# A change to a kernel

A Trainium2 kernel in Tile for eight cores. Each change is traced through the code before it is run; then its result is given, and at the end why.

## The reference

~~~python
import numpy as np
import jax
import jax.numpy as jnp
def _softmax(x, axis=-1):
    return jax.nn.softmax(x, axis=axis)
def _gelu(x):
    return jax.nn.gelu(x, approximate=True)
def _silu(x):
    return jax.nn.silu(x)
def _sigmoid(x):
    return jax.nn.sigmoid(x)
def _layernorm(x, axis=-1, eps=1e-05):
    m = jnp.mean(x, axis=axis, keepdims=True)
    v = jnp.var(x, axis=axis, keepdims=True)
    return (x - m) / jnp.sqrt(v + eps)
def _scatter_add(tgt, idx, src, axis=0):
    return tgt.at[idx].add(src)
def _segment_sum(src, seg, n):
    return jax.ops.segment_sum(src, seg, n)
kernel_name = 'mk_adaln_d1_jaxref_r8_ee359a'
def setup_float32(seed: int=0):
    np.random.seed(seed)
    _w = jnp.asarray
    def _L0_attn_setup():
        import jax, jax.numpy as jnp
        import numpy as np
        HIDDEN = 512
        NHQ = 32
        NHKV = 8
        HEAD_DIM = HIDDEN // NHQ
        THETA = 10000.0
        def _rope(x, theta_base):
            b, h, s, d = x.shape
            inv_freq = 1.0 / theta_base ** (jnp.arange(0, d, 2, dtype=jnp.float32)[:d // 2] / d)
            freqs = jnp.arange(s, dtype=jnp.float32)[:, None] * inv_freq[None, :]
            cos = jnp.cos(freqs).astype(x.dtype)
            sin = jnp.sin(freqs).astype(x.dtype)
            x1, x2 = (x[..., :d // 2], x[..., d // 2:])
            return jnp.concatenate([x1 * cos - x2 * sin, x2 * cos + x1 * sin], axis=-1)
        key = jax.random.key(0)
        ks = jax.random.split(key, 5)
        std = 1.0 / np.sqrt(HIDDEN)
        x = jax.random.normal(ks[0], (2, 256, HIDDEN), dtype=jnp.float32)
        Wq = jax.random.normal(ks[1], (HIDDEN, HIDDEN), dtype=jnp.float32) * std
        Wk = jax.random.normal(ks[2], (HIDDEN, NHKV * HEAD_DIM), dtype=jnp.float32) * std
        Wv = jax.random.normal(ks[3], (HIDDEN, NHKV * HEAD_DIM), dtype=jnp.float32) * std
        Wo = jax.random.normal(ks[4], (HIDDEN, HIDDEN), dtype=jnp.float32) * std
        return {'x': x, 'Wq': Wq, 'Wk': Wk, 'Wv': Wv, 'Wo': Wo}
    _L0_attn_in = _L0_attn_setup()
    def _L0_ffn_setup():
        import jax, jax.numpy as jnp
        import numpy as np
        M = 512
        K = 512
        def _make_2to4_mask(key, shape):
            scores = jax.random.normal(key, shape)
            g = scores.reshape(shape[0], shape[1] // 4, 4)
            rank = jnp.argsort(jnp.argsort(-jnp.abs(g), axis=-1), axis=-1)
            return (rank < 2).reshape(shape).astype(jnp.float32)
        key = jax.random.key(0)
        k_x, k_w12, k_b12, k_w3, k_b3, k_m = jax.random.split(key, 6)
        x = jax.random.normal(k_x, (4, 256, K), dtype=jnp.float32)
        w12_dense = jax.random.normal(k_w12, (2 * M, K), dtype=jnp.float32) * (1.0 / np.sqrt(K))
        mask12 = _make_2to4_mask(k_m, (2 * M, K))
        w12 = w12_dense * mask12
        b12 = jax.random.normal(k_b12, (2 * M,), dtype=jnp.float32) * 0.01
        w3 = jax.random.normal(k_w3, (M, M), dtype=jnp.float32) * (1.0 / np.sqrt(M))
        b3 = jax.random.normal(k_b3, (M,), dtype=jnp.float32) * 0.01
        return {'x': x, 'w12': w12, 'b12': b12, 'w3': w3, 'b3': b3}
    _L0_ffn_in = _L0_ffn_setup()
    _L0_c = _w((lambda *s: np.random.randn(*s).astype(np.float32) * 0.05)(4, 512))
    _L0_wmod = _w((lambda *s: np.random.randn(*s).astype(np.float32) * 0.05)(512, 6 * 512) * 512 ** (-0.5))
    _d = {'L0_attn_x': _L0_attn_in['x'], 'L0_attn_Wq': _L0_attn_in['Wq'], 'L0_attn_Wk': _L0_attn_in['Wk'], 'L0_attn_Wv': _L0_attn_in['Wv'], 'L0_attn_Wo': _L0_attn_in['Wo'], 'L0_ffn_w12': _L0_ffn_in['w12'], 'L0_ffn_b12': _L0_ffn_in['b12'], 'L0_ffn_w3': _L0_ffn_in['w3'], 'L0_ffn_b3': _L0_ffn_in['b3'], 'L0_c': _L0_c, 'L0_wmod': _L0_wmod}
    _x0 = _d['L0_attn_x']
    _d['L0_attn_x'] = jax.random.normal(jax.random.fold_in(jax.random.key(0), 1), (4, 256, 512), dtype=_x0.dtype)
    del _x0
    return _d
def reference_float32(L0_attn_x, L0_attn_Wq, L0_attn_Wk, L0_attn_Wv, L0_attn_Wo, L0_ffn_w12, L0_ffn_b12, L0_ffn_w3, L0_ffn_b3, L0_c, L0_wmod):
    def _L0_attn_ref(x, Wq, Wk, Wv, Wo):
        import jax, jax.numpy as jnp
        import numpy as np
        HIDDEN = 512
        NHQ = 32
        NHKV = 8
        HEAD_DIM = HIDDEN // NHQ
        THETA = 10000.0
        def _rope(x, theta_base):
            b, h, s, d = x.shape
            inv_freq = 1.0 / theta_base ** (jnp.arange(0, d, 2, dtype=jnp.float32)[:d // 2] / d)
            freqs = jnp.arange(s, dtype=jnp.float32)[:, None] * inv_freq[None, :]
            cos = jnp.cos(freqs).astype(x.dtype)
            sin = jnp.sin(freqs).astype(x.dtype)
            x1, x2 = (x[..., :d // 2], x[..., d // 2:])
            return jnp.concatenate([x1 * cos - x2 * sin, x2 * cos + x1 * sin], axis=-1)
        b, s, _ = x.shape
        q_per_kv = NHQ // NHKV
        q = (x @ Wq).reshape(b, s, NHQ, HEAD_DIM).transpose(0, 2, 1, 3)
        k = (x @ Wk).reshape(b, s, NHKV, HEAD_DIM).transpose(0, 2, 1, 3)
        v = (x @ Wv).reshape(b, s, NHKV, HEAD_DIM).transpose(0, 2, 1, 3)
        q = _rope(q, THETA)
        k = _rope(k, THETA)
        qg = q.reshape(b, NHKV, q_per_kv, s, HEAD_DIM)
        scores = jnp.einsum('bkgqd,bkmd->bkgqm', qg, k) / np.sqrt(HEAD_DIM)
        causal = jnp.tril(jnp.ones((s, s), dtype=bool))
        scores = jnp.where(causal, scores, -jnp.inf)
        attn = jax.nn.softmax(scores, axis=-1)
        out = jnp.einsum('bkgqm,bkmd->bkgqd', attn, v)
        out = out.reshape(b, NHQ, s, HEAD_DIM).transpose(0, 2, 1, 3).reshape(b, s, HIDDEN)
        return out @ Wo
    def _L0_ffn_ref(x, w12, b12, w3, b3):
        import jax, jax.numpy as jnp
        import numpy as np
        M = 512
        K = 512
        def _make_2to4_mask(key, shape):
            scores = jax.random.normal(key, shape)
            g = scores.reshape(shape[0], shape[1] // 4, 4)
            rank = jnp.argsort(jnp.argsort(-jnp.abs(g), axis=-1), axis=-1)
            return (rank < 2).reshape(shape).astype(jnp.float32)
        x12 = jnp.einsum('bsk,mk->bsm', x, w12) + b12
        x1, x2 = jnp.split(x12, 2, axis=-1)
        x4 = jax.nn.silu(x1) * x2
        return jnp.einsum('bsm,nm->bsn', x4, w3) + b3
    x = L0_attn_x
    mod = (_silu(L0_c) @ L0_wmod).reshape(L0_c.shape[0], 6, 1, -1)
    sa, ca, ga, sb, cb, gb = (mod[:, 0], mod[:, 1], mod[:, 2], mod[:, 3], mod[:, 4], mod[:, 5])
    ga = (2 * (ga >= 0) - 1) * jnp.maximum(jnp.abs(ga), 0.25)
    gb = (2 * (gb >= 0) - 1) * jnp.maximum(jnp.abs(gb), 0.25)
    h = _layernorm(x, axis=-1) * (1 + ca) + sa
    x = x + ga * _L0_attn_ref(h, L0_attn_Wq, L0_attn_Wk, L0_attn_Wv, L0_attn_Wo)
    h = _layernorm(x, axis=-1) * (1 + cb) + sb
    x = x + gb * _L0_ffn_ref(h, L0_ffn_w12, L0_ffn_b12, L0_ffn_w3, L0_ffn_b3)
    return x
_drawn_inputs = setup_float32
def setup_float32(seed=0):
    import zlib
    import numpy as np
    out = dict(_drawn_inputs(seed))
    spreads = {}
    factors = {'L0_ffn_b12': 31.453, 'L0_ffn_b3': 23.24}
    for name, (base, spread) in spreads.items():
        noise = np.random.default_rng([zlib.crc32(name.encode()), seed]).standard_normal(out[name].shape)
        drawn = base * np.exp(spread * noise) if base else spread * noise
        out[name] = jnp.asarray(drawn.astype(out[name].dtype))
    for name, factor in factors.items():
        out[name] = (out[name] * factor).astype(out[name].dtype)
    return out
def setup_inputs():
    return {k: jnp.asarray(v).astype(jnp.bfloat16) for k, v in setup_float32(0).items()}
def reference(**inputs):
    out = reference_float32(**{k: v.astype(jnp.float32) for k, v in inputs.items()})
    return jax.tree.map(lambda v: v.astype(jnp.bfloat16), out)
~~~

## The kernel

This version passes the check below.

~~~python
import numpy as np
import ml_dtypes
import concourse.bass as bass
from concourse import mybir
from concourse.libnrt import (
    TRN2_NUM_CORES_PER_NODE,
    PhysicalAddress,
    get_dma_mask_from_physical,
    logical_to_physical_core_id,
)
A = mybir.ActivationFunctionType
O = mybir.AluOpType
BF = mybir.dt.bfloat16
F32 = mybir.dt.float32
CORES = ("core_a", "core_b", "hbm")
GROUPS = [list(range(8))]
def input_shard_spec():
    return {
        "L0_attn_x": (("core_a", "core_b"), None, None),
        "L0_ffn_w12": (CORES, None),
        "L0_ffn_w3": (CORES, None),
        "L0_wmod": (None, CORES),
    }
def _consts():
    inv = 1.0 / 10000.0 ** (np.arange(0, 16, 2) / 16.0)
    rot = np.zeros((128, 128), np.float32)
    for j in range(4):
        b = 32 * j
        for r in range(8):
            for a, c in ((r, r), (r + 24, r), (r + 8, r + 8), (r + 16, r + 8),
                         (r + 8, r + 16), (r + 16, r + 16), (r, r + 24), (r + 24, r + 24)):
                rot[b + a, b + c] = 1.0
    perm = np.zeros((2, 128, 256), np.float32)
    rest = np.zeros((2, 128, 256 + 128 + 128), np.float32)
    for h in range(2):
        order = [np.arange(64) + 64 * blk for blk in (h, 1 - h, 3 - h, 2 + h)]
        t0 = np.concatenate(order[:2])
        t1 = np.concatenate(order[2:])
        tok = np.concatenate([t0, t1])
        ang = tok[None, :] * inv[:, None]
        cos, sin = np.cos(ang), np.sin(ang)
        rest[h, :, 0:256] = np.tile(np.concatenate([cos, cos, sin, -sin], 0), (4, 1))
        for k, t in enumerate((t0, t1)):
            perm[h, t - 128 * k, 128 * k + np.arange(128)] = 1.0
            rest[h, :, 256 + 64 * k:320 + 64 * k] = t[:, None] <= t[None, :64]
        rest[h, :, 384:512] = rot
    return perm.astype(ml_dtypes.bfloat16), rest.astype(ml_dtypes.bfloat16)
def kernel(tc, ins, outs):
    E = mybir.EngineType
    with (
        tc.sbuf_pool(name="sb", bufs=1) as sb,
        tc.psum_pool(name="ps", bufs=1) as ps,
        tc.manual_schedule(engines={E.PE, E.Activation, E.DVE, E.Pool, E.SP}),
    ):
        _body(tc, ins, outs, sb, ps)
def _body(tc, ins, outs, sb, ps):
    nc = tc.nc
    E = mybir.EngineType
    pe, dve, act, pool, sp = nc.tensor, nc.vector, nc.scalar, nc.gpsimd, nc.sync
    ins = {k: v[tuple(slice(None) for _ in v.shape)] for k, v in ins.items()}
    x, out = ins["L0_attn_x"], outs[0][:, :, :]
    cperm, crest = _consts()
    cperm = nc.inline_tensor(cperm, name="adaln_perm")
    crest = nc.inline_tensor(crest, name="adaln_rest")
    def T(name, shape, dt=BF, **kw):
        return sb.tile(shape, dt, name=name, **kw)
    def S(name, dt=F32):
        return ps.tile([128, 2, 512 if dt is F32 else 1024], dt, tag="S", bufs=3, name=name)
    def OB(name, shape, dt=F32):
        return ps.tile(list(shape), dt, tag="o", bufs=2, name=name)
    ones = T("ones", [128, 512])
    nhalf = T("nhalf", [128, 1], F32)
    vA = T("vA", [128, 2, 8, 17])
    ident = T("ident", [128, 128])
    sel = T("sel", [8, 8, 128])
    c16 = T("c16", [16, 128])
    wm = T("wm", [128, 4, 384])
    xt = [T(f"x{k}", [128, 512]) for k in range(2)]
    pmt = T("pmt", [128, 256])
    cst = T("cst", [128, 512])
    wk = T("wk", [128, 4, 128])
    wv = T("wv", [128, 4, 128])
    wq = [T(f"wq{s}", [128, 4, 256]) for s in range(2)]
    wo = T("wo", [128, 4, 512])
    w12s = T("w12s", [128, 512])
    w3s = T("w3s", [64, 512])
    b12 = T("b12", [1, 1024])
    b3 = T("b3", [1, 512])
    kp = "(c p) f -> p c f"
    wmd = ins["L0_wmod"].rearrange(kp, p=128)
    wqd = ins["L0_attn_Wq"].rearrange(kp, p=128)
    act.dma_start(out=xt[0][:], in_=x[0, 0:128, :])
    act.preload_act_table(A.Exp)
    sp.dma_start(out=c16[:], in_=ins["L0_c"].rearrange("b (c p) -> (b c) p", p=128))
    sp.dma_start(out=wm[:, 0:2], in_=wmd[:, 0:2])
    sp.dma_start(out=xt[1][:], in_=x[0, 128:256, :])
    sp.dma_start(out=wm[:, 2:4], in_=wmd[:, 2:4])
    pid = act.partition_id()
    h01 = pid % 2
    act.dma_start(out=pmt[:], in_=cperm[bass.ds(h01, 1), :, :].rearrange("o p f -> (o p) f"))
    sp.dma_start(out=wk[:], in_=ins["L0_attn_Wk"].rearrange(kp, p=128))
    sp.dma_start(out=wq[0][:], in_=wqd[:, :, 0:256])
    rope = cst[:, 0:256]
    mask = [cst[:, 256:320], cst[:, 320:384]]
    rotP = cst[:, 384:512]
    perm = [pmt[:, 0:128], pmt[:, 128:256]]
    dve.memset(ones[:], 1.0)
    pool.affine_select(out=ident[:], in_=ones[:, 0:128], pattern=[[-1, 128]], compare_op=O.is_equal,
                       fill=0.0, base=0, channel_multiplier=1)
    pool.memset(nhalf[:], -0.5)
    pool.memset(vA[:], 1.0)
    pool.tensor_copy(sel[:], ident[0:8, 0:8].unsqueeze(2).to_broadcast([8, 8, 128]))
    phT = S("phT", BF)
    early = S("early")
    def warm(n, cols=512):
        for _ in range(n):
            pe.matmul(early[:, 0, 0:cols], ones[:, 0:128], ones[:, 0:cols], start=True, stop=True)
    warm(4)
    th = T("th", [16, 128], F32)
    sc16 = T("sc16", [16, 128])
    sct = T("sct", [128, 4, 4])
    act.activation(th[:], c16[:], A.Tanh, scale=0.5)
    dve.scalar_tensor_tensor(sc16[:], th[:], 1.0, c16[:], op0=O.add, op1=O.mult)
    pct = OB("pct", (128, 16), BF)
    pe.transpose(pct[:], sc16[:], ident[0:16, 0:16])
    dve.tensor_copy(sct[:], pct[:].rearrange("p (b c) -> p c b", b=4))
    warm(4)
    mv = [T(f"mv{k}", [128, 2], F32) for k in range(3)]
    rs = [T(f"rs{k}", [128, 1], F32) for k in range(3)]
    hn = [T(f"hn{k}", [128, 512]) for k in range(2)]
    def stats(k, srcs):
        st = T(f"st{k}", [128, len(srcs), 6], F32)
        for i, src in enumerate(srcs):
            dve.bn_stats(st[:, i, :], src)
        dve.bn_aggr(mv[k][:], st[:].rearrange("p n s -> p (n s)"))
        dve.tensor_scalar(mv[k][:, 1:2], mv[k][:, 1:2], 1e-5, None, op0=O.add)
        pool.tensor_tensor(rs[k][:], mv[k][:, 1:2], nhalf[:], op=O.pow)
    stats(0, [xt[0][:]])
    stats(1, [xt[1][:]])
    pm = OB("pm", (128, 3, 4))
    for j in range(3):
        for k in range(4):
            pe.matmul(pm[:, j, :], wm[:, k, 128 * j:128 * (j + 1)], sct[:, k, :], start=k == 0, stop=k == 3)
    msend = T("msend", [128, 8, 3], F32)
    for h in range(2):
        act.activation(msend[:].rearrange("p (b h) j -> p b h j", h=2)[:, :, h, :],
                       pm[:].rearrange("p j b -> p b j"), A.Copy, scale=0.5)
    act.dma_start(out=cst[:], in_=crest[bass.ds(h01, 1), :, :].rearrange("o p f -> (o p) f"))
    act.copy(w12s[0:1, 0:1], msend[0:1, 0, 0:1])
    sp.dma_start(out=w12s[:], in_=ins["L0_ffn_w12"])
    sp.dma_start(out=w3s[:], in_=ins["L0_ffn_w3"])
    sp.dma_start(out=wv[:], in_=ins["L0_attn_Wv"].rearrange(kp, p=128))
    sp.dma_start(out=wq[1][:], in_=wqd[:, :, 256:512])
    sp.dma_start(out=wo[:], in_=ins["L0_attn_Wo"].rearrange(kp, p=128))
    sp.dma_start(out=b12[:], in_=ins["L0_ffn_b12"].unsqueeze(0))
    sp.dma_start(out=b3[:], in_=ins["L0_ffn_b3"].unsqueeze(0))
    modr = T("modr", [128, 8, 3], F32)
    with tc.collective(replica_groups=GROUPS, shared_outs=[modr[:]], sems=1) as cc:
        (recv,) = cc.sems
        inc = cc.remote_dma_broadcast_einops(modr[:], msend[:], remote_sem=recv, rearrange="R p S f -> S p R f")
        cc.wait_inc(recv, inc, acquire=[modr[:]])
    mod = modr[:].rearrange("p r j -> p (r j)")
    sa, ca, ga, sb_, cb, gb = (mod[:, 4 * i:4 * i + 4] for i in range(6))
    wk2 = T("wk2", [128, 4, 8, 2, 16])
    wq2 = T("wq2", [128, 4, 2, 4, 4, 2, 16])
    wk5 = wk[:].rearrange("p c (g d) -> p c g d", g=8)
    wq6 = [w[:].rearrange("p c (j i d) -> p c i j d", j=4, i=4) for w in wq]
    wkd = wk2[:].rearrange("p c (s j) a d -> p c s (j a d)", s=2)
    wqd_ = wq2[:].rearrange("p c s i j a d -> p c s i (j a d)")
    def dupq(eng, c, s):
        eng.tensor_copy(wq2[:, c, s], wq6[s][:, c].unsqueeze(3).to_broadcast([128, 4, 4, 2, 16]))
    phv = phT[:].rearrange("p b (f t) -> p b f t", f=4)
    phf = [phv[:, f // 2, f % 2, :] for f in range(4)]
    warm(4)
    for k in range(2):
        dve.tensor_scalar(hn[k][:], xt[k][:], mv[k][:, 0:1], rs[k][:, 0:1], op0=O.subtract, op1=O.mult)
        for f in range(4):
            pe.transpose(phf[f][:, 128 * k:128 * (k + 1)], hn[k][:, 128 * f:128 * (f + 1)], perm[k])
        if k == 0:
            dve.tensor_copy(wk2[:], wk5.unsqueeze(3).to_broadcast([128, 4, 8, 2, 16]))
            warm(2)
    warm(3)
    ca1 = T("ca1", [128, 4], F32)
    hT = T("hT", [128, 4, 256])
    dve.tensor_scalar(ca1[:], ca, 1.0, None, op0=O.add)
    for f in (0, 2, 1, 3):
        if f >= 2:
            act.activation(hT[:, f, :], phf[f], A.Identity, scale=ca1[:, f:f + 1], bias=sa[:, f:f + 1])
        else:
            dve.tensor_scalar(hT[:, f, :], phf[f], ca1[:, f:f + 1], sa[:, f:f + 1], op0=O.mult, op1=O.add)
    dupq(pool, 1, 0)
    dupq(dve, 0, 0)
    dupq(dve, 2, 0)
    dupq(dve, 3, 0)
    kcs = T("kcs", [128, 2, 256])
    krT = T("krT", [128, 2, 256])
    qT = [T(f"qT{s}", [128, 4, 128]) for s in range(2)]
    qown = hT[:].rearrange("p c (k t) -> p c k t", k=2)[:, :, :, 0:64]
    rq = rope.rearrange("p (k t) -> p k t", k=2)[:, :, 0:64].unsqueeze(1).to_broadcast([128, 2, 2, 64])
    pk = [None, None]
    pq = [None, None]
    forder = (0, 2, 1, 3)
    def k_mm(s):
        pk[s] = OB("pk", (128, 256))
        for n, c in enumerate(forder):
            pe.matmul(pk[s][:], wkd[:, c, s], hT[:, c, :], start=n == 0, stop=n == 3)
    def k_rope(s):
        dve.tensor_tensor(kcs[:, s, :], pk[s][:], rope, op=O.mult)
    def k_rot(s):
        pr = OB("pr", (128, 256))
        pe.matmul(pr[:], rotP, kcs[:, s, :], start=True, stop=True)
        act.copy(krT[:, s, :], pr[:])
    def qslice(s, i):
        return pq[s][:, i // 2, 128 * (i % 2):128 * (i % 2) + 128]
    def q_mm(s, rng):
        if pq[s] is None:
            pq[s] = S("pq")
        for i in rng:
            for n, c in enumerate(forder):
                pe.matmul(qslice(s, i).rearrange("p (k t) -> p k t", k=2), wqd_[:, c, s, i], qown[:, c],
                          start=n == 0, stop=n == 3)
    def q_rope(s, b):
        dve.tensor_tensor(qT[s][:, 2 * b:2 * b + 2, :].rearrange("p i (k t) -> p i k t", k=2),
                          pq[s][:, b, 0:256].rearrange("p (i k t) -> p i k t", i=2, k=2), rq, op=O.mult)
    k_mm(0)
    k_rope(0)
    q_mm(0, (0, 1))
    k_rot(0)
    q_rope(0, 0)
    q_mm(0, (2, 3))
    q_rope(0, 1)
    pw = OB("pw", (128, 768), BF)
    for c in range(4):
        pe.transpose(pw[:, 128 * c:128 * (c + 1)], w12s[:, 128 * c:128 * (c + 1)], ident[:])
    for c in range(4):
        pe.transpose(pw[:, 512 + 64 * c:512 + 64 * (c + 1)], w3s[:, 128 * c:128 * (c + 1)], ident[0:64, 0:64])
    wsend = T("wsend", [128, 768])
    dve.tensor_copy(wsend[:], pw[:])
    wall = T("wall", [128, 8, 768])
    with tc.collective(replica_groups=GROUPS, shared_outs=[wall[:]], sems=1) as cc:
        (recv,) = cc.sems
        inc = cc.remote_dma_broadcast_einops(wall[:], wsend[:], remote_sem=recv, repeat="R p f -> S p R f")
        cc.wait_inc(recv, inc, acquire=[wall[:]])
    w12T = wall[:, :, 0:512].rearrange("p r (c m) -> p r c m", c=4)
    w3T = wall[:, :, 512:768].rearrange("p r (c n) -> p r c n", c=4)
    et = {}
    on = T("on", [128, 512])
    oT = T("oT", [128, 4, 128])
    def scores(u):
        s, j0 = divmod(2 * u, 4)
        t0, t1 = S("t0"), S("t1")
        for t in range(2):
            for d in range(2):
                j = j0 + d
                r = slice(32 * j, 32 * j + 32)
                if t == 0:
                    pe.matmul(t0[:, d, :], krT[r, s, 0:128], qT[s][r], start=True, stop=True,
                              tile_position=(32 * j, 0))
                else:
                    pe.matmul(t1[:, d, 0:256], krT[r, s, 128:256], qT[s][r, :, 64:128], start=True, stop=True,
                              tile_position=(32 * j, 0))
        e0 = T("e0", [128, 8, 128], bufs=2)
        e1 = T("e1", [128, 8, 64], bufs=2)
        act.activation(e0[:].rearrange("p (d i) t -> p d (i t)", d=2), t0[:], A.Exp, scale=0.25)
        act.activation(e1[:].rearrange("p (d i) t -> p d (i t)", d=2), t1[:, :, 0:256], A.Exp, scale=0.25)
        et[u] = (e0, e1)
    def masks(u):
        e0, e1 = et[u]
        dve.tensor_tensor(e0[:, :, 0:64], e0[:, :, 0:64], mask[0].unsqueeze(1).to_broadcast([128, 8, 64]), op=O.mult)
        dve.tensor_tensor(e1[:], e1[:], mask[1].unsqueeze(1).to_broadcast([128, 8, 64]), op=O.mult)
    def pvs(u):
        e0, e1 = et[u]
        po = OB("po", (128, 8, 17))
        for i in range(8):
            g = 2 * u + i // 4
            pe.matmul(po[:, i, :], e0[:, i, :], vA[:, 0, g, :], start=True, stop=False, skip_group_check=True)
            pe.matmul(po[64:128, i, :], e1[:, i, :], vA[:, 1, g, :], start=False, stop=True, skip_group_check=True)
        return po
    def norm(u, po):
        rl = T("rl", [128, 8, 1], F32, bufs=2)
        dve.reciprocal(rl[:], po[:, :, 16:17])
        dve.tensor_tensor(on[:, 128 * u:128 * (u + 1)].rearrange("p (n d) -> p n d", n=8),
                          po[:, :, 0:16], rl[:].to_broadcast([128, 8, 16]), op=O.mult)
    def otr(f):
        poT = OB("poT", (128, 128), BF)
        pe.transpose(poT[:], on[:, 128 * f:128 * (f + 1)], ident[:])
        dve.tensor_copy(oT[:, f, :], poT[:])
    scores(0)
    pv = OB("pv", (128, 2, 128))
    for k in range(2):
        for c in range(4):
            pe.matmul(pv[:, k, :], hT[:, c, 128 * k:128 * (k + 1)], wv[:, c, :], start=c == 0, stop=c == 3)
    dve.tensor_copy(vA[:, :, :, 0:16], pv[:].rearrange("p k (g d) -> p k g d", g=8))
    cb1 = T("cb1", [128, 4], F32)
    sg = T("sg", [128, 2, 4], F32)
    ab = T("ab", [128, 2, 4], F32)
    gc = T("gc", [128, 8])
    gT = T("gT", [8, 128])
    gab = mod.rearrange("p (k f) -> p k f", f=4)[:, 2:6:3, :]
    dve.tensor_scalar(cb1[:], cb, 1.0, None, op0=O.add)
    dve.tensor_scalar(sg[:], gab, 0.0, 2.0, op0=O.is_ge, op1=O.mult)
    dve.tensor_scalar(sg[:], sg[:], 1.0, None, op0=O.subtract)
    dve.tensor_tensor(ab[:], gab, sg[:], op=O.mult)
    dve.scalar_tensor_tensor(gc[:].rearrange("p (k f) -> p k f", k=2), ab[:], 0.25, sg[:], op0=O.max, op1=O.mult)
    pgt = OB("pgt", (8, 128), BF)
    pe.transpose(pgt[:], gc[:], ident[:])
    dve.tensor_copy(gT[:], pgt[:])
    wog = T("wog", [128, 4, 512])
    w3g = T("w3g", [128, 4, 512])
    b3g = T("b3g", [1, 512])
    gbc = []
    k_mm(1)
    k_rope(1)
    for n in range(2):
        pg = OB("pg", (128, 512))
        for f in range(4):
            pe.matmul(pg[:, 128 * f:128 * (f + 1)], sel[:, 4 * n + f, :], gT[:], start=True, stop=True)
        g = T(f"gbc{n}", [128, 512])
        dve.tensor_copy(g[:], pg[:])
        gbc.append(g)
    dupq(pool, 0, 1)
    dupq(pool, 1, 1)
    dupq(dve, 2, 1)
    dupq(dve, 3, 1)
    for c in range(4):
        pool.tensor_tensor(wog[:, c, :], wo[:, c, :], gbc[0][:], op=O.mult)
    for c in range(4):
        pool.tensor_tensor(w3g[:, c, :].rearrange("p (r n) -> p r n", r=8), w3T[:, :, c, :],
                           gbc[1][:].rearrange("p (r n) -> p r n", r=8), op=O.mult)
    masks(0)
    k_rot(1)
    q_mm(1, range(4))
    q_rope(1, 0)
    q_rope(1, 1)
    scores(1)
    norm(0, pvs(0))
    masks(1)
    scores(2)
    otr(0)
    norm(1, pvs(1))
    masks(2)
    dve.tensor_tensor(b3g[:], b3[:], gbc[1][0:1, :], op=O.mult)
    scores(3)
    otr(1)
    act.preload_act_table(A.Silu)
    px = S("px")
    def wo_mm(c, stop=False):
        for b in range(2):
            pe.matmul(px[:, b, 0:256], oT[:, c, :], wog[:, c, 256 * b:256 * (b + 1)], start=False, stop=stop,
                      skip_group_check=True)
    for b in range(2):
        pe.matmul(px[0:64, b, 0:256], perm[0][:, 0:64], xt[0][:, 256 * b:256 * (b + 1)], start=True, stop=False,
                  skip_group_check=True)
        pe.matmul(px[64:128, b, 0:256], perm[1][:, 0:64], xt[1][:, 256 * b:256 * (b + 1)], start=True, stop=False,
                  skip_group_check=True)
    norm(2, pvs(2))
    masks(3)
    wo_mm(0)
    wo_mm(1)
    otr(2)
    norm(3, pvs(3))
    wo_mm(2)
    otr(3)
    wo_mm(3, True)
    ph2 = S("ph2", BF)
    pz0 = S("pz0")
    def warm2(n, cols=512):
        for _ in range(n):
            pe.matmul(pz0[:, 0, 0:cols], ones[:, 0:128], ones[:, 0:cols], start=True, stop=True)
    warm2(8)
    h2 = T("h2", [128, 512])
    nb = T("nb", [128, 1], F32)
    stats(2, [px[:, b, 0:256] for b in range(2)])
    h2T = T("h2T", [128, 4, 128])
    dve.tensor_scalar(nb[:], mv[2][:, 0:1], rs[2][:, 0:1], -1.0, op0=O.mult, op1=O.mult)
    dve.tensor_scalar(h2[:, 0:256], px[:, 0, 0:256], mv[2][:, 0:1], rs[2][:, 0:1], op0=O.subtract, op1=O.mult)
    act.activation(h2[:, 256:512], px[:, 1, 0:256], A.Identity, scale=rs[2][:, 0:1], bias=nb[:, 0:1])
    pf2 = [ph2[:, f // 2, 128 * (f % 2):128 * (f % 2) + 128] for f in range(4)]
    for f in range(4):
        pe.transpose(pf2[f], h2[:, 128 * f:128 * (f + 1)], ident[:])
    for f in forder:
        if f >= 2:
            act.activation(h2T[:, f, :], pf2[f], A.Identity, scale=cb1[:, f:f + 1], bias=sb_[:, f:f + 1])
        else:
            dve.tensor_scalar(h2T[:, f, :], pf2[f], cb1[:, f:f + 1], sb_[:, f:f + 1], op0=O.mult, op1=O.add)
    x4T = T("x4T", [128, 4, 128])
    pz1 = [OB("pz1", (128, 256)) for _ in range(2)]
    pz = [[pz0[:, 0, 0:256], pz0[:, 1, 0:256]], [pz1[0][:], pz1[1][:]]]
    for a in range(2):
        for half in range(2):
            for u in range(2):
                r = 4 * half + 2 * a + u
                p = pz[a][half][:, 128 * u:128 * (u + 1)]
                pe.matmul(p, b12[0:1, 128 * r:128 * (r + 1)], ones[0:1, 0:128], start=True, stop=False)
                for n, c in enumerate(forder):
                    pe.matmul(p, w12T[:, r, c, :], h2T[:, c, :], start=False, stop=n == 3)
    for a in range(2):
        sil = T("sil", [128, 256], F32, bufs=2)
        act.activation(sil[:], pz[a][0], A.Silu)
        dve.tensor_tensor(x4T[:, 2 * a:2 * a + 2, :].rearrange("p u q -> p (u q)"), pz[a][1], sil[:], op=O.mult)
    for b in range(2):
        cols = slice(256 * b, 256 * b + 256)
        pe.matmul(px[:, b, 0:256], ones[0:1, 0:128], b3g[:, cols], start=False, stop=False, skip_group_check=True)
        for c in range(2):
            pe.matmul(px[:, b, 0:256], x4T[:, c, :], w3g[:, c, cols], start=False, stop=False, skip_group_check=True)
    res = [T(f"res{b}", [128, 256]) for b in range(2)]
    for b in range(2):
        cols = slice(256 * b, 256 * b + 256)
        for c in range(2, 4):
            pe.matmul(px[:, b, 0:256], x4T[:, c, :], w3g[:, c, cols], start=False, stop=c == 3, skip_group_check=True)
    act.copy(res[0][:], px[:, 0, 0:256])
    dve.tensor_copy(res[1][:], px[:, 1, 0:256])
    every = [T(f"every{b}", [128, 7, 256]) for b in range(2)]
    for b in range(2):
        pool.memset(every[b][:], 0.0)
    with tc.collective(replica_groups=GROUPS, shared_outs=[e[:] for e in every], sems=2) as cc:
        recv = cc.sems
        for arm in tc.SwitchCoreId([E.Pool], n=2 * TRN2_NUM_CORES_PER_NODE):
            rank = arm.logical % 8
            root = logical_to_physical_core_id(arm.logical - rank, arm.node_id_4, trn_type="TRN2")
            if rank:
                pa = PhysicalAddress.from_phys(root)
                mask_e = get_dma_mask_from_physical(arm.pa.phys, root)
                for b in range(2):
                    cc.remote_dma(every[b][:, rank - 1, :], res[b][:], remote_sem=recv[b], pid=pa.pnc,
                                  routing_id=pa.rid, dma_engine_mask=mask_e)
            else:
                cc.wait_entry_barrier(synchronizes=[])
                for b in range(2):
                    total = 0
                    for r in range(1, 8):
                        src = logical_to_physical_core_id(arm.logical + r, arm.node_id_4, trn_type="TRN2")
                        total += bin(get_dma_mask_from_physical(src, root)).count("1")
                    cc.wait_inc(recv[b], total, acquire=[every[b][:]])
    for b in range(2):
        cols = slice(256 * b, 256 * b + 256)
        ob = out[:, :, cols]
        act.dma_start(out=ob[0, 0:64, :], in_=res[b][0:64, :])
        act.dma_start(out=ob[0, 192:256, :], in_=res[b][64:128, :])
        sp.dma_start(out=ob[:, 64:192, :].rearrange("b p f -> p b f"), in_=every[b][:, 0:7:2, :])
        act.dma_start(out=ob[1:4, 0:64, :].rearrange("b p f -> p b f"), in_=every[b][0:64, 1:7:2, :])
        sp.dma_start(out=ob[1:4, 192:256, :].rearrange("b p f -> p b f"), in_=every[b][64:128, 1:7:2, :])
~~~

## The check

Each version is built for the chip and then run in the instruction-level simulator with its race detector on. The run must end, and the outputs must be finite and agree with the reference within bounds. A version can fail by a data race, a semaphore race, a deadlock, NaN or inf, wrong values, a read of memory that it has not written, or a refusal by the build. The simulator fills memory that was never written with NaN and refuses most reads of bytes that still belong to an earlier tile. Tile gives a tile its slot at its first write; tiles of one tag take their slots in the order in which the code first writes them, while other ready work may be reordered; a deadlock over slots is found when the kernel is built.

## Change 1, to the kernel above

~~~diff
--- before.py
+++ after.py
@@ -65,12 +65,17 @@
     def T(name, shape, dt=BF, **kw):
         return sb.tile(shape, dt, name=name, **kw)
     def S(name, dt=F32):
-        return ps.tile([128, 2, 512 if dt is F32 else 1024], dt, tag="S", bufs=3, name=name)
+        return ps.tile([128, 2, 512 if dt is F32 else 1024], dt, tag="S", bufs=2, name=name)
     def OB(name, shape, dt=F32):
         return ps.tile(list(shape), dt, tag="o", bufs=2, name=name)
+    def TB(name, shape, dt=F32):
+        return ps.tile(list(shape), dt, tag="t", bufs=2, name=name)
     ones = T("ones", [128, 512])
     nhalf = T("nhalf", [128, 1], F32)
-    vA = T("vA", [128, 2, 8, 17])
+    eps = T("eps", [128, 1], F32)
+    vz = T("vz", [128, 2, 8, 48])
+    oz = T("oz", [128, 48])
+    every = [T(f"every{b}", [128, 7, 512]) for b in range(1)]
     ident = T("ident", [128, 128])
     sel = T("sel", [8, 8, 128])
     c16 = T("c16", [16, 128])
@@ -89,15 +94,12 @@
     kp = "(c p) f -> p c f"
     wmd = ins["L0_wmod"].rearrange(kp, p=128)
     wqd = ins["L0_attn_Wq"].rearrange(kp, p=128)
-    act.dma_start(out=xt[0][:], in_=x[0, 0:128, :])
-    act.preload_act_table(A.Exp)
+    act.preload_act_table_set("exp_and_others")
     sp.dma_start(out=c16[:], in_=ins["L0_c"].rearrange("b (c p) -> (b c) p", p=128))
+    sp.dma_start(out=xt[0][:], in_=x[0, 0:128, :])
     sp.dma_start(out=wm[:, 0:2], in_=wmd[:, 0:2])
     sp.dma_start(out=xt[1][:], in_=x[0, 128:256, :])
     sp.dma_start(out=wm[:, 2:4], in_=wmd[:, 2:4])
-    pid = act.partition_id()
-    h01 = pid % 2
-    act.dma_start(out=pmt[:], in_=cperm[bass.ds(h01, 1), :, :].rearrange("o p f -> (o p) f"))
     sp.dma_start(out=wk[:], in_=ins["L0_attn_Wk"].rearrange(kp, p=128))
     sp.dma_start(out=wq[0][:], in_=wqd[:, :, 0:256])
     rope = cst[:, 0:256]
@@ -108,9 +110,12 @@
     pool.affine_select(out=ident[:], in_=ones[:, 0:128], pattern=[[-1, 128]], compare_op=O.is_equal,
                        fill=0.0, base=0, channel_multiplier=1)
     pool.memset(nhalf[:], -0.5)
-    pool.memset(vA[:], 1.0)
+    pool.memset(eps[:], 1e-5)
+    pool.memset(vz[:], 0.0)
+    pool.memset(oz[:], 0.0)
+    pool.memset(oz[:, 16:32], 1.0)
     pool.tensor_copy(sel[:], ident[0:8, 0:8].unsqueeze(2).to_broadcast([8, 8, 128]))
-    phT = S("phT", BF)
+    pool.memset(every[0][:], 0.0)
     early = S("early")
     def warm(n, cols=512):
         for _ in range(n):
@@ -120,11 +125,15 @@
     sc16 = T("sc16", [16, 128])
     sct = T("sct", [128, 4, 4])
     act.activation(th[:], c16[:], A.Tanh, scale=0.5)
+    pid = act.partition_id()
+    h01 = pid % 2
+    act.dma_start(out=pmt[:], in_=cperm[bass.ds(h01, 1), :, :].rearrange("o p f -> (o p) f"))
+    act.preload_act_table_set("natural_log_exp_and_others")
     dve.scalar_tensor_tensor(sc16[:], th[:], 1.0, c16[:], op0=O.add, op1=O.mult)
-    pct = OB("pct", (128, 16), BF)
+    pct = TB("pct", (128, 16), BF)
     pe.transpose(pct[:], sc16[:], ident[0:16, 0:16])
     dve.tensor_copy(sct[:], pct[:].rearrange("p (b c) -> p c b", b=4))
-    warm(4)
+    warm(3)
     mv = [T(f"mv{k}", [128, 2], F32) for k in range(3)]
     rs = [T(f"rs{k}", [128, 1], F32) for k in range(3)]
     hn = [T(f"hn{k}", [128, 512]) for k in range(2)]
@@ -133,11 +142,15 @@
         for i, src in enumerate(srcs):
             dve.bn_stats(st[:, i, :], src)
         dve.bn_aggr(mv[k][:], st[:].rearrange("p n s -> p (n s)"))
-        dve.tensor_scalar(mv[k][:, 1:2], mv[k][:, 1:2], 1e-5, None, op0=O.add)
-        pool.tensor_tensor(rs[k][:], mv[k][:, 1:2], nhalf[:], op=O.pow)
+        if k < 2:
+            act.activation(rs[k][:], mv[k][:, 1:2], A.Ln, bias=eps[:, 0:1])
+            act.activation(rs[k][:], rs[k][:], A.Exp, scale=-0.5)
+        else:
+            dve.tensor_scalar(mv[k][:, 1:2], mv[k][:, 1:2], 1e-5, None, op0=O.add)
+            pool.tensor_tensor(rs[k][:], mv[k][:, 1:2], nhalf[:], op=O.pow)
     stats(0, [xt[0][:]])
     stats(1, [xt[1][:]])
-    pm = OB("pm", (128, 3, 4))
+    pm = TB("pm", (128, 3, 4))
     for j in range(3):
         for k in range(4):
             pe.matmul(pm[:, j, :], wm[:, k, 128 * j:128 * (j + 1)], sct[:, k, :], start=k == 0, stop=k == 3)
@@ -151,7 +164,10 @@
     sp.dma_start(out=w3s[:], in_=ins["L0_ffn_w3"])
     sp.dma_start(out=wv[:], in_=ins["L0_attn_Wv"].rearrange(kp, p=128))
     sp.dma_start(out=wq[1][:], in_=wqd[:, :, 256:512])
-    sp.dma_start(out=wo[:], in_=ins["L0_attn_Wo"].rearrange(kp, p=128))
+    wod = ins["L0_attn_Wo"].rearrange("(s a i d) f -> s i a d f", s=2, a=8, i=2, d=16)
+    for s in range(2):
+        for i in range(2):
+            sp.dma_start(out=wo[:, 2 * s + i, :], in_=wod[s, i])
     sp.dma_start(out=b12[:], in_=ins["L0_ffn_b12"].unsqueeze(0))
     sp.dma_start(out=b3[:], in_=ins["L0_ffn_b3"].unsqueeze(0))
     modr = T("modr", [128, 8, 3], F32)
@@ -169,9 +185,8 @@
     wqd_ = wq2[:].rearrange("p c s i j a d -> p c s i (j a d)")
     def dupq(eng, c, s):
         eng.tensor_copy(wq2[:, c, s], wq6[s][:, c].unsqueeze(3).to_broadcast([128, 4, 4, 2, 16]))
-    phv = phT[:].rearrange("p b (f t) -> p b f t", f=4)
-    phf = [phv[:, f // 2, f % 2, :] for f in range(4)]
-    warm(4)
+    phT = [OB("phT", (128, 2, 256), BF) for _ in range(2)]
+    phf = [phT[f // 2][:, f % 2, :] for f in range(4)]
     for k in range(2):
         dve.tensor_scalar(hn[k][:], xt[k][:], mv[k][:, 0:1], rs[k][:, 0:1], op0=O.subtract, op1=O.mult)
         for f in range(4):
@@ -179,7 +194,7 @@
         if k == 0:
             dve.tensor_copy(wk2[:], wk5.unsqueeze(3).to_broadcast([128, 4, 8, 2, 16]))
             warm(2)
-    warm(3)
+    warm(2)
     ca1 = T("ca1", [128, 4], F32)
     hT = T("hT", [128, 4, 256])
     dve.tensor_scalar(ca1[:], ca, 1.0, None, op0=O.add)
@@ -188,7 +203,19 @@
             act.activation(hT[:, f, :], phf[f], A.Identity, scale=ca1[:, f:f + 1], bias=sa[:, f:f + 1])
         else:
             dve.tensor_scalar(hT[:, f, :], phf[f], ca1[:, f:f + 1], sa[:, f:f + 1], op0=O.mult, op1=O.add)
+    cb1 = T("cb1", [128, 4], F32)
+    sg = T("sg", [128, 2, 4], F32)
+    ab = T("ab", [128, 2, 4], F32)
+    gc = T("gc", [128, 8])
+    gT = T("gT", [8, 128])
+    gab = mod.rearrange("p (k f) -> p k f", f=4)[:, 2:6:3, :]
+    pool.tensor_scalar(sg[:], gab, 0.0, 2.0, op0=O.is_ge, op1=O.mult)
+    pool.tensor_scalar(sg[:], sg[:], 1.0, None, op0=O.subtract)
+    pool.tensor_tensor(ab[:], gab, sg[:], op=O.mult)
+    pool.tensor_scalar(ab[:], ab[:], 0.25, None, op0=O.max)
+    pool.tensor_tensor(gc[:].rearrange("p (k f) -> p k f", k=2), ab[:], sg[:], op=O.mult)
     dupq(pool, 1, 0)
+    pool.tensor_scalar(cb1[:], cb, 1.0, None, op0=O.add)
     dupq(dve, 0, 0)
     dupq(dve, 2, 0)
     dupq(dve, 3, 0)
@@ -229,6 +256,17 @@
     q_rope(0, 0)
     q_mm(0, (2, 3))
     q_rope(0, 1)
+    gbc = []
+    pgt = TB("pgt", (8, 128), BF)
+    pe.transpose(pgt[:], gc[:], ident[:])
+    act.copy(gT[:], pgt[:])
+    for n in range(2):
+        pg = TB("pg", (128, 512))
+        for f in range(4):
+            pe.matmul(pg[:, 128 * f:128 * (f + 1)], sel[:, 4 * n + f, :], gT[:], start=True, stop=True)
+        g = T(f"gbc{n}", [128, 512])
+        act.copy(g[:], pg[:])
+        gbc.append(g)
     pw = OB("pw", (128, 768), BF)
     for c in range(4):
         pe.transpose(pw[:, 128 * c:128 * (c + 1)], w12s[:, 128 * c:128 * (c + 1)], ident[:])
@@ -244,138 +282,136 @@
     w12T = wall[:, :, 0:512].rearrange("p r (c m) -> p r c m", c=4)
     w3T = wall[:, :, 512:768].rearrange("p r (c n) -> p r c n", c=4)
     et = {}
-    on = T("on", [128, 512])
-    oT = T("oT", [128, 4, 128])
-    def scores(u):
+    oT = T("oT", [128, 2, 256])
+    oL = [None, None]
+    def scores0(u):
         s, j0 = divmod(2 * u, 4)
-        t0, t1 = S("t0"), S("t1")
-        for t in range(2):
-            for d in range(2):
-                j = j0 + d
-                r = slice(32 * j, 32 * j + 32)
-                if t == 0:
-                    pe.matmul(t0[:, d, :], krT[r, s, 0:128], qT[s][r], start=True, stop=True,
-                              tile_position=(32 * j, 0))
-                else:
-                    pe.matmul(t1[:, d, 0:256], krT[r, s, 128:256], qT[s][r, :, 64:128], start=True, stop=True,
-                              tile_position=(32 * j, 0))
+        t0 = S("t0")
+        for d in range(2):
+            j = j0 + d
+            r = slice(32 * j, 32 * j + 32)
+            pe.matmul(t0[:, d, :], krT[r, s, 0:128], qT[s][r], start=True, stop=True, tile_position=(32 * j, 0))
         e0 = T("e0", [128, 8, 128], bufs=2)
+        act.activation(e0[:].rearrange("p (d i) t -> p d (i t)", d=2), t0[:], A.Exp, scale=0.25)
+        et[u] = [e0]
+    def scores1(u):
+        s, j0 = divmod(2 * u, 4)
+        t1 = [TB("t1", (128, 256)) for _ in range(2)]
+        for d in range(2):
+            j = j0 + d
+            r = slice(32 * j, 32 * j + 32)
+            pe.matmul(t1[d][:], krT[r, s, 128:256], qT[s][r, :, 64:128], start=True, stop=True,
+                      tile_position=(32 * j, 0))
         e1 = T("e1", [128, 8, 64], bufs=2)
-        act.activation(e0[:].rearrange("p (d i) t -> p d (i t)", d=2), t0[:], A.Exp, scale=0.25)
-        act.activation(e1[:].rearrange("p (d i) t -> p d (i t)", d=2), t1[:, :, 0:256], A.Exp, scale=0.25)
-        et[u] = (e0, e1)
+        for d in range(2):
+            act.activation(e1[:, 4 * d:4 * d + 4, :].rearrange("p i t -> p (i t)"), t1[d][:], A.Exp, scale=0.25)
+        et[u].append(e1)
     def masks(u):
         e0, e1 = et[u]
         dve.tensor_tensor(e0[:, :, 0:64], e0[:, :, 0:64], mask[0].unsqueeze(1).to_broadcast([128, 8, 64]), op=O.mult)
         dve.tensor_tensor(e1[:], e1[:], mask[1].unsqueeze(1).to_broadcast([128, 8, 64]), op=O.mult)
     def pvs(u):
         e0, e1 = et[u]
-        po = OB("po", (128, 8, 17))
-        for i in range(8):
-            g = 2 * u + i // 4
-            pe.matmul(po[:, i, :], e0[:, i, :], vA[:, 0, g, :], start=True, stop=False, skip_group_check=True)
-            pe.matmul(po[64:128, i, :], e1[:, i, :], vA[:, 1, g, :], start=False, stop=True, skip_group_check=True)
-        return po
-    def norm(u, po):
-        rl = T("rl", [128, 8, 1], F32, bufs=2)
-        dve.reciprocal(rl[:], po[:, :, 16:17])
-        dve.tensor_tensor(on[:, 128 * u:128 * (u + 1)].rearrange("p (n d) -> p n d", n=8),
-                          po[:, :, 0:16], rl[:].to_broadcast([128, 8, 16]), op=O.mult)
-    def otr(f):
-        poT = OB("poT", (128, 128), BF)
-        pe.transpose(poT[:], on[:, 128 * f:128 * (f + 1)], ident[:])
-        dve.tensor_copy(oT[:, f, :], poT[:])
-    scores(0)
+        s, j0 = divmod(2 * u, 4)
+        if oL[s] is None:
+            oL[s] = OB("oL", (128, 2, 256))
+        for kt in range(2):
+            for hh in range(2):
+                z = slice(16 - 16 * hh, 48 - 16 * hh)
+                for w in range(2):
+                    for d in range(2):
+                        j = j0 + d
+                        o = oL[s][32 * j:32 * j + 32, w, :].rearrange("p (i q) -> p i q", i=2)
+                        i0 = 4 * d + 2 * hh
+                        rhs = e1[:, i0:i0 + 2, :] if kt else e0[:, i0:i0 + 2, :]
+                        lhsT = oz[:, z] if w else vz[:, kt, 4 * s + j, z]
+                        pe.matmul(o[:, :, 64:128] if kt else o, lhsT, rhs, start=kt == 0 and hh == 0 and w == 0,
+                                  stop=kt == 1 and hh == 1, tile_position=(0, 32 * j), skip_group_check=True)
+    def norm(s, r=slice(0, 128)):
+        rl = T("rl", [128, 256], F32, bufs=2)
+        act.activation(rl[r], oL[s][r, 1, :], A.Ln)
+        act.activation(rl[r], rl[r], A.Exp, scale=-1.0)
+        dve.tensor_tensor(oT[r, s, :], oL[s][r, 0, :], rl[r], op=O.mult)
+    scores0(0)
+    scores1(0)
     pv = OB("pv", (128, 2, 128))
     for k in range(2):
         for c in range(4):
             pe.matmul(pv[:, k, :], hT[:, c, 128 * k:128 * (k + 1)], wv[:, c, :], start=c == 0, stop=c == 3)
-    dve.tensor_copy(vA[:, :, :, 0:16], pv[:].rearrange("p k (g d) -> p k g d", g=8))
-    cb1 = T("cb1", [128, 4], F32)
-    sg = T("sg", [128, 2, 4], F32)
-    ab = T("ab", [128, 2, 4], F32)
-    gc = T("gc", [128, 8])
-    gT = T("gT", [8, 128])
-    gab = mod.rearrange("p (k f) -> p k f", f=4)[:, 2:6:3, :]
-    dve.tensor_scalar(cb1[:], cb, 1.0, None, op0=O.add)
-    dve.tensor_scalar(sg[:], gab, 0.0, 2.0, op0=O.is_ge, op1=O.mult)
-    dve.tensor_scalar(sg[:], sg[:], 1.0, None, op0=O.subtract)
-    dve.tensor_tensor(ab[:], gab, sg[:], op=O.mult)
-    dve.scalar_tensor_tensor(gc[:].rearrange("p (k f) -> p k f", k=2), ab[:], 0.25, sg[:], op0=O.max, op1=O.mult)
-    pgt = OB("pgt", (8, 128), BF)
-    pe.transpose(pgt[:], gc[:], ident[:])
-    dve.tensor_copy(gT[:], pgt[:])
+    dve.tensor_copy(vz[:, :, :, 16:32], pv[:].rearrange("p k (g d) -> p k g d", g=8))
     wog = T("wog", [128, 4, 512])
     w3g = T("w3g", [128, 4, 512])
     b3g = T("b3g", [1, 512])
-    gbc = []
+    masks(0)
+    scores0(1)
     k_mm(1)
     k_rope(1)
-    for n in range(2):
-        pg = OB("pg", (128, 512))
-        for f in range(4):
-            pe.matmul(pg[:, 128 * f:128 * (f + 1)], sel[:, 4 * n + f, :], gT[:], start=True, stop=True)
-        g = T(f"gbc{n}", [128, 512])
-        dve.tensor_copy(g[:], pg[:])
-        gbc.append(g)
-    dupq(pool, 0, 1)
-    dupq(pool, 1, 1)
-    dupq(dve, 2, 1)
+    for c in range(3):
+        dupq(pool, c, 1)
     dupq(dve, 3, 1)
     for c in range(4):
         pool.tensor_tensor(wog[:, c, :], wo[:, c, :], gbc[0][:], op=O.mult)
+    pool.tensor_tensor(b3g[:], b3[:], gbc[1][0:1, :], op=O.mult)
     for c in range(4):
         pool.tensor_tensor(w3g[:, c, :].rearrange("p (r n) -> p r n", r=8), w3T[:, :, c, :],
                            gbc[1][:].rearrange("p (r n) -> p r n", r=8), op=O.mult)
-    masks(0)
+    scores1(1)
     k_rot(1)
+    pvs(0)
+    masks(1)
     q_mm(1, range(4))
     q_rope(1, 0)
     q_rope(1, 1)
-    scores(1)
-    norm(0, pvs(0))
-    masks(1)
-    scores(2)
-    otr(0)
-    norm(1, pvs(1))
+    scores0(2)
+    scores1(2)
+    pvs(1)
     masks(2)
-    dve.tensor_tensor(b3g[:], b3[:], gbc[1][0:1, :], op=O.mult)
-    scores(3)
-    otr(1)
-    act.preload_act_table(A.Silu)
-    px = S("px")
+    scores0(3)
+    norm(0)
+    scores1(3)
+    px = [TB("px", (128, 256)) for _ in range(2)]
     def wo_mm(c, stop=False):
         for b in range(2):
-            pe.matmul(px[:, b, 0:256], oT[:, c, :], wog[:, c, 256 * b:256 * (b + 1)], start=False, stop=stop,
-                      skip_group_check=True)
+            pe.matmul(px[b][:], oT[:, c // 2, 128 * (c % 2):128 * (c % 2) + 128], wog[:, c, 256 * b:256 * (b + 1)],
+                      start=False, stop=stop, skip_group_check=True)
+    pvs(2)
+    masks(3)
     for b in range(2):
-        pe.matmul(px[0:64, b, 0:256], perm[0][:, 0:64], xt[0][:, 256 * b:256 * (b + 1)], start=True, stop=False,
+        pe.matmul(px[b][0:64, :], perm[0][:, 0:64], xt[0][:, 256 * b:256 * (b + 1)], start=True, stop=False,
                   skip_group_check=True)
-        pe.matmul(px[64:128, b, 0:256], perm[1][:, 0:64], xt[1][:, 256 * b:256 * (b + 1)], start=True, stop=False,
+        pe.matmul(px[b][64:128, :], perm[1][:, 0:64], xt[1][:, 256 * b:256 * (b + 1)], start=True, stop=False,
                   skip_group_check=True)
-    norm(2, pvs(2))
-    masks(3)
     wo_mm(0)
     wo_mm(1)
-    otr(2)
-    norm(3, pvs(3))
+    pvs(3)
+    norm(1)
+    act.preload_act_table(A.Silu)
     wo_mm(2)
-    otr(3)
     wo_mm(3, True)
-    ph2 = S("ph2", BF)
-    pz0 = S("pz0")
+    pz = [S("pz") for _ in range(2)]
     def warm2(n, cols=512):
         for _ in range(n):
-            pe.matmul(pz0[:, 0, 0:cols], ones[:, 0:128], ones[:, 0:cols], start=True, stop=True)
-    warm2(8)
+            pe.matmul(pz[0][:, 0, 0:cols], ones[:, 0:128], ones[:, 0:cols], start=True, stop=True)
+    warm2(5)
     h2 = T("h2", [128, 512])
     nb = T("nb", [128, 1], F32)
-    stats(2, [px[:, b, 0:256] for b in range(2)])
+    stats(2, [px[b][:] for b in range(2)])
     h2T = T("h2T", [128, 4, 128])
     dve.tensor_scalar(nb[:], mv[2][:, 0:1], rs[2][:, 0:1], -1.0, op0=O.mult, op1=O.mult)
-    dve.tensor_scalar(h2[:, 0:256], px[:, 0, 0:256], mv[2][:, 0:1], rs[2][:, 0:1], op0=O.subtract, op1=O.mult)
-    act.activation(h2[:, 256:512], px[:, 1, 0:256], A.Identity, scale=rs[2][:, 0:1], bias=nb[:, 0:1])
-    pf2 = [ph2[:, f // 2, 128 * (f % 2):128 * (f % 2) + 128] for f in range(4)]
+    act.activation(h2[:, 256:512], px[1][:], A.Identity, scale=rs[2][:, 0:1], bias=nb[:, 0:1])
+    dve.tensor_scalar(h2[:, 0:256], px[0][:], mv[2][:, 0:1], rs[2][:, 0:1], op0=O.subtract, op1=O.mult)
+    ph2 = [OB("ph2", (128, 2, 128), BF) for _ in range(2)]
+    pf2 = [ph2[f // 2][:, f % 2, :] for f in range(4)]
+    def zreg(r):
+        return pz[(r % 4) // 2][:, r // 4, 128 * (r % 2):128 * (r % 2) + 128]
+    def z_mm(r, c, stop):
+        pe.matmul(zreg(r), w12T[:, r, c, :], h2T[:, c, :], start=False, stop=stop, skip_group_check=True)
+    for r in range(8):
+        pe.matmul(zreg(r), b12[0:1, 128 * r:128 * (r + 1)], ones[0:1, 0:128], start=r % 2 == 0, stop=False,
+                  skip_group_check=True)
+    for b in range(2):
+        pe.matmul(px[b][:], ones[0:1, 0:128], b3g[:, 256 * b:256 * b + 256], start=False, stop=False,
+                  skip_group_check=True)
     for f in range(4):
         pe.transpose(pf2[f], h2[:, 128 * f:128 * (f + 1)], ident[:])
     for f in forder:
@@ -384,35 +420,26 @@
         else:
             dve.tensor_scalar(h2T[:, f, :], pf2[f], cb1[:, f:f + 1], sb_[:, f:f + 1], op0=O.mult, op1=O.add)
     x4T = T("x4T", [128, 4, 128])
-    pz1 = [OB("pz1", (128, 256)) for _ in range(2)]
-    pz = [[pz0[:, 0, 0:256], pz0[:, 1, 0:256]], [pz1[0][:], pz1[1][:]]]
+    rorder = (0, 1, 4, 5, 2, 3, 6, 7)
+    for c in forder[:2]:
+        for r in rorder:
+            z_mm(r, c, False)
     for a in range(2):
-        for half in range(2):
-            for u in range(2):
-                r = 4 * half + 2 * a + u
-                p = pz[a][half][:, 128 * u:128 * (u + 1)]
-                pe.matmul(p, b12[0:1, 128 * r:128 * (r + 1)], ones[0:1, 0:128], start=True, stop=False)
-                for n, c in enumerate(forder):
-                    pe.matmul(p, w12T[:, r, c, :], h2T[:, c, :], start=False, stop=n == 3)
+        for r in rorder[4 * a:4 * a + 4]:
+            for c in forder[2:]:
+                z_mm(r, c, c == 3)
+        sil = T("sil", [128, 256], F32, bufs=2)
+        act.activation(sil[:], pz[a][:, 0, 0:256], A.Silu)
+        dve.tensor_tensor(x4T[:, 2 * a:2 * a + 2, :].rearrange("p u q -> p (u q)"), pz[a][:, 1, 0:256], sil[:],
+                          op=O.mult)
     for a in range(2):
-        sil = T("sil", [128, 256], F32, bufs=2)
-        act.activation(sil[:], pz[a][0], A.Silu)
-        dve.tensor_tensor(x4T[:, 2 * a:2 * a + 2, :].rearrange("p u q -> p (u q)"), pz[a][1], sil[:], op=O.mult)
-    for b in range(2):
-        cols = slice(256 * b, 256 * b + 256)
-        pe.matmul(px[:, b, 0:256], ones[0:1, 0:128], b3g[:, cols], start=False, stop=False, skip_group_check=True)
-        for c in range(2):
-            pe.matmul(px[:, b, 0:256], x4T[:, c, :], w3g[:, c, cols], start=False, stop=False, skip_group_check=True)
-    res = [T(f"res{b}", [128, 256]) for b in range(2)]
-    for b in range(2):
-        cols = slice(256 * b, 256 * b + 256)
-        for c in range(2, 4):
-            pe.matmul(px[:, b, 0:256], x4T[:, c, :], w3g[:, c, cols], start=False, stop=c == 3, skip_group_check=True)
-    act.copy(res[0][:], px[:, 0, 0:256])
-    dve.tensor_copy(res[1][:], px[:, 1, 0:256])
-    every = [T(f"every{b}", [128, 7, 256]) for b in range(2)]
-    for b in range(2):
-        pool.memset(every[b][:], 0.0)
+        for b in range(2):
+            for c in (2 * a, 2 * a + 1):
+                pe.matmul(px[b][:], x4T[:, c, :], w3g[:, c, 256 * b:256 * b + 256], start=False, stop=c == 3,
+                          skip_group_check=True)
+    res = T("res", [128, 512])
+    act.copy(res[:, 0:256], px[0][:])
+    dve.tensor_copy(res[:, 256:512], px[1][:])
     with tc.collective(replica_groups=GROUPS, shared_outs=[e[:] for e in every], sems=2) as cc:
         recv = cc.sems
         for arm in tc.SwitchCoreId([E.Pool], n=2 * TRN2_NUM_CORES_PER_NODE):
@@ -422,7 +449,7 @@
                 pa = PhysicalAddress.from_phys(root)
                 mask_e = get_dma_mask_from_physical(arm.pa.phys, root)
                 for b in range(2):
-                    cc.remote_dma(every[b][:, rank - 1, :], res[b][:], remote_sem=recv[b], pid=pa.pnc,
+                    cc.remote_dma(every[0][64 * b:64 * b + 64, rank - 1, :], res[64 * b:64 * b + 64, :], remote_sem=recv[b], pid=pa.pnc,
                                   routing_id=pa.rid, dma_engine_mask=mask_e)
             else:
                 cc.wait_entry_barrier(synchronizes=[])
@@ -431,12 +458,12 @@
                     for r in range(1, 8):
                         src = logical_to_physical_core_id(arm.logical + r, arm.node_id_4, trn_type="TRN2")
                         total += bin(get_dma_mask_from_physical(src, root)).count("1")
-                    cc.wait_inc(recv[b], total, acquire=[every[b][:]])
+                    cc.wait_inc(recv[b], total, acquire=[every[0][64 * b:64 * b + 64]])
+    act.dma_start(out=out[0, 0:64, :], in_=res[0:64, :])
+    act.dma_start(out=out[0, 192:256, :], in_=res[64:128, :])
     for b in range(2):
-        cols = slice(256 * b, 256 * b + 256)
-        ob = out[:, :, cols]
-        act.dma_start(out=ob[0, 0:64, :], in_=res[b][0:64, :])
-        act.dma_start(out=ob[0, 192:256, :], in_=res[b][64:128, :])
-        sp.dma_start(out=ob[:, 64:192, :].rearrange("b p f -> p b f"), in_=every[b][:, 0:7:2, :])
-        act.dma_start(out=ob[1:4, 0:64, :].rearrange("b p f -> p b f"), in_=every[b][0:64, 1:7:2, :])
-        sp.dma_start(out=ob[1:4, 192:256, :].rearrange("b p f -> p b f"), in_=every[b][64:128, 1:7:2, :])
+        p = slice(64 * b, 64 * b + 64)
+        odd = out[:, 64 + 64 * b:128 + 64 * b, :]
+        even = out[1:4, 192 * b:192 * b + 64, :]
+        sp.dma_start(out=odd.rearrange("b p f -> p b f"), in_=every[0][p, 0:7:2, :])
+        act.dma_start(out=even.rearrange("b p f -> p b f"), in_=every[0][p, 1:7:2, :])
~~~

### Trace

1. Hunks in order.
- Tag "S" drops to 2 buffers and tag "t" (2 buffers) is new. `vA` becomes `vz` [128,2,8,48] plus `oz` [128,48]; `eps` is new; `every` becomes one [128,7,512] tile.
- The `xt[0]` load moves to SP, the `pmt` load and `pid` go after Tanh, and table sets are named.
- `every[0]` is zeroed early on Pool; `phT` leaves tag "S".
- `stats` for k<2 uses Ln and Exp; `pct` and `pm` move to tag "t".
- `wo` is loaded by four permuted DMAs.
- Gate arithmetic moves to Pool, and `pgt`/`pg` move earlier with ACT copies.
- Scores split into `scores0`/`scores1`; `pvs` writes a transposed `oL` through column tiles; `norm` uses Ln/Exp; `otr` goes.
- `px`, `pz`, `ph2` are regrouped; bias matmuls come earlier.
- `res` is one tile; the final gather is split by partition halves.

2. PSUM space. "S" is 2 x [128,2,512] fp32 = 2 x 4 KiB = 4 banks. "o": the largest is `oL`, 2x256 fp32 = 2 KiB, so 2 banks. "t": `pg` is 512 fp32, so 2 banks. The sum is 8 banks of 8, an exact fit.

3. Do slots of "S" form a cycle? First writes: `early` a, `pq0` b, `t0(0)` a, `t0(1)` b, `pq1` a, `t0(2)` b, `t0(3)` a, `pz[0]` b, `pz[1]` a. The last `early` write is the `warm(2)` before `hT`, ahead of `t0(0)`. `t0(1)` needs `q_rope(0,1)`, written earlier on DVE. `pq1` needs the Exp of `t0(0)`. `t0(3)` needs `q_rope(1,1)`, whose inputs precede it on PE. No cycle.

4. Tag "o": `phT0` a, `phT1` b, `pk0` a, `pr0` b, `pw` a, `pv` b, `pk1` a, `pr1` b, `oL[0]` a, `oL[1]` b, `ph2` a, b. `oL[0]` lives from `pvs(0)` to `norm(0)`; the only later tile before its release is `oL[1]`, at `pvs(2)`, which needs the `krT` copy of `pr1`. Then `ph2[0]` follows `norm(0)` and `ph2[1]` follows `norm(1)`. Closed.

5. Tag "t": `pct` a, `pm` b, `pgt` a, `pg0` b, `pg1` a, then `t1` pairs, then `px` pair. `pg1` waits for `act.copy(gT[:], pgt[:])`; each `t1` pair waits for Exps issued before on ACT. `px` waits for the Exps of u=3, which do not depend on `px`. Closed.

6. Engine order in the attention. PE: scores0(0), scores1(0), pv, scores0(1), k_mm(1), scores1(1), k_rot(1), pvs(0), q_mm(1), scores0(2). DVE: vz copy, masks(0), k_rope(1), dupq, masks(1), q_rope. Does masks(1) block anything PE needs for it? It needs e1(1), from scores1(1), which precedes k_rot(1). The `e0`/`e1` pair has 2 buffers: u=2 waits for `pvs(0)`, ahead of scores0(2) on PE; u=3 waits for `pvs(1)`, also ahead. `q_mm(1)` waits for `dupq(pool, c, 1)`, and Pool's earlier work depends only on `mod`. No cycle.

7. `pvs` arithmetic. For hh=0, `z` = 16:48: `vz` gives v then zeros, so output rows 0-15 hold v sums. For hh=1, `z` = 0:32 gives zeros then v, rows 16-31. The ones in `oz[:, 16:32]` do the same for row sums. Heads: `i0 = 4*d + 2*hh`, so column block ilo is head 2hh+ilo of group 4s+j. Row 32j+16hh+d, block ilo, corresponds to feature 256s+64j+32hh+16ilo+d. `wod` "(s a i d)" with a=2j+hh gives 256s+32a+16i+d on partition 16a+d. They agree, and `wo_mm` takes c=2s+ilo.

8. Written-bits in `oL`. Start is set only at kt=0, hh=0, w=0, once per quadrant j. The Trainium skill's PSUM page says first_mm clears the whole bank over the written quadrants and a later unflagged matmul overwrites where the bit is clear. Thus the first w=1 write overwrites columns 256-511, and hh=1 and kt=1 add. d=0 and d=1 use different quadrants. kt=1 writes `o[:, :, 64:128]`, 2x64, matching e1's [128,2,64]. The K=128, M=32 column tile (0,32j) matches the output's start partition.

9. Can `norm` take Ln of zero or of unwritten bytes? For s=0, `pvs(0)` fills partitions 0-63 and `pvs(1)` 64-127 before `norm(0)`. Each query keeps its own key under `t <= t`, so sums are positive. Finite.

10. Tables. Tanh runs under exp_and_others, which the ScalarE page lists with tanh; natural_log_exp_and_others holds exp and ln, and copy/identity are fillers. Silu is preloaded after `norm(1)`'s Exp; nothing later uses Exp or Ln.

11. The new `eps`, `oz`, `vz` are written by Pool before use; `vz[:,:,:,16:32]` is overwritten by DVE before `pvs(0)`. Pool operands (`modr`, `sg`, `ab`, `gbc` among them) are all SBUF, so no PSUM reaches GpSimd. The `gab` slice 2:6:3 gives k=2 and 5.

12. `px`: start=True on partitions 0-63 then 64-127, distinct quadrants. The b3 matmul follows the `px` readers that write `h2` in program order, so tracked dependencies hold it. `zreg`: r=0 starts pz0 bank 0 and clears the warm2 bits; r=1 overwrites columns 128-255; r=2 is pz1 bank 0; r=4 pz0 bank 1; r=7 pz1 bank 1. Half r//4 and a=(r%4)//2 match the Silu and product reads.

13. The `wo` DMA: out [128,512], in `wod[s, i]` [8,16,512]. Element count and order agree (65536, partition 16a+d). Would the builder refuse the differing rank? No printed line or rule decides; some risk remains.

14. Gather. Sender rank sends two halves [64,512] to `every[0][64b:64b+64, rank-1]` on `recv[b]`; the root waits for the summed mask counts per b and acquires that same half. Bytes of the halves are disjoint and semaphores separate. `res` is fully written by ACT and DVE before either half is sent. The `every` memset sits earlier on Pool than the collective's Pool code, so zeroing precedes it. Are the counts still right with 64 partitions? The total is per mask bit for each send, unchanged in form, and 64 divides evenly by any power of two up to 16.

15. Output rows: `odd` b=0 is rows 64-127 from partitions 0-63, b=1 rows 128-191; `even` b=0 rows 0-63, b=1 rows 192-255. With `res` covering batch 0 rows 0-63 and 192-255, all 4x256 rows are written over 512 columns.

16. Weighing: no certain fault emerges. The riskiest access is the accumulation of two column ranges under one start in `oL`, closed by `start=kt == 0 and hh == 0 and w == 0`. The rank mismatch of the `wo` load is the main residual doubt, and the half-partition remote send the next. A pass is forecast.

Verdict before the run: it passes the check (chance of passing: 77 in 100).

### Result

The version passed the check.

## Why change 1 passed

A near version gave wrong values:

~~~text
AssertionError: relative error 5.690030e-02 > 2e-2
assert 0.05690029801223513 < 0.02
~~~

From that version to this one (the hunks that bear on the fault; 16 others are left out):

~~~diff
--- before.py
+++ after.py
@@ -306,9 +326,10 @@
                         rhs = e1[:, i0:i0 + 2, :] if kt else e0[:, i0:i0 + 2, :]
                         lhsT = oz[:, z] if w else vz[:, kt, 4 * s + j, z]
-                        pe.matmul(o[:, :, 64:128] if kt else o, lhsT, rhs, start=kt == 0 and hh == 0,
+                        pe.matmul(o[:, :, 64:128] if kt else o, lhsT, rhs, start=kt == 0 and hh == 0 and w == 0,
                                   stop=kt == 1 and hh == 1, tile_position=(0, 32 * j), skip_group_check=True)
     def norm(s, r=slice(0, 128)):
         rl = T("rl", [128, 256], F32, bufs=2)
-        dve.reciprocal(rl[r], oL[s][r, 1, :])
+        act.activation(rl[r], oL[s][r, 1, :], A.Ln)
+        act.activation(rl[r], rl[r], A.Exp, scale=-1.0)
         dve.tensor_tensor(oT[r, s, :], oL[s][r, 0, :], rl[r], op=O.mult)
     scores0(0)
@@ -411,5 +408,5 @@
         pe.matmul(zreg(r), w12T[:, r, c, :], h2T[:, c, :], start=False, stop=stop, skip_group_check=True)
     for r in range(8):
-        pe.matmul(zreg(r), b12[0:1, 128 * r:128 * (r + 1)], ones[0:1, 0:128], start=True, stop=False,
+        pe.matmul(zreg(r), b12[0:1, 128 * r:128 * (r + 1)], ones[0:1, 0:128], start=r % 2 == 0, stop=False,
                   skip_group_check=True)
     for b in range(2):
~~~

The likeliest breaks were two sets of banks, those of `oL` and of `pz`, where several column ranges accumulate under one start. The PSUM page's rule decides: a start matmul clears the written-bits of the whole 2 KiB bank on the quadrants it writes, not the data, and a later matmul without start overwrites where the bit is clear.

`oL` has columns 0-255 (w=0) and 256-511 (w=1) in one bank. `start=kt == 0 and hh == 0 and w == 0` clears each quadrant once. The near version had `start=kt == 0 and hh == 0`: its w=1 start cleared the w=0 bits, so the hh=1, w=0 matmul overwrote. Its shifted weights give zeros on rows 0-15 of each quadrant, so those heads lost their kt=0 sum. The row sums stayed right, being started last; values stayed finite.

`zreg` has the same trap: r and r+1 share a bank. With `start=True` for every r, r=1 cleared r=0's bits, and `z_mm(0, c, False)` overwrote the bias. `start=r % 2 == 0` keeps it.

Both agree with finite values and `relative error 5.690030e-02`; the message names neither, and the share of each is not run. The parent kernel's bias matmul was followed at once by its own products, before the next start.

On a chip. No chip run of this version is shown, and a pass in the simulator leaves that open.

The trace in hindsight. Step 8 decided it, with step 12 for `zreg`: one start per quadrant or bank, later ranges overwrite then add.

Step 6: "Pool's earlier work depends only on `mod`" is false. `affine_select` reads `ones`, written by DVE, and `dupq(pool, 1, 0)` reads the loaded `wq[0]`. Neither waits on later work, nor does the send of `wsend`, also ahead of `dupq(pool, c, 1)` on Pool, so the conclusion holds.

Step 5: "each `t1` pair waits for Exps" is false for the first pair. Its slots held `pg0` and `pg1`, so it waits for the two `act.copy(g[:], pg[:])`. Those also stand earlier on ACT, so the tag still closes.

Step 14: "so zeroing precedes it" rests on a guess. Pool order on the root does not order a peer's write; the collective with `shared_outs` must, and its builder lines are not printed. The mask counts for 64 partitions were also guessed. The pass settles both for the simulator, and step 13's rank doubt about the `wo` load. Step 14's "the root waits" is also inexact: `cc.wait_inc` as called here only announces a count and holds no engine, and it is the root's later accesses to the acquired half that wait for it.

To carry over. When several column ranges of one PSUM bank accumulate in interleaved order, check that no later start falls in that bank and quadrant while an earlier range still has matmuls to add.
